# A change to a kernel

A Trainium2 kernel in Tile for eight cores. Each change is traced through the code before it is run; then its result is given, and at the end why.

## The inputs

From the reference program:

~~~python
kernel_name = 'mk_vit_tower_d1_tok_img1024_r4_2ecd1b'
~~~

The reference program's inputs, by name, type and shape, before any split over the cores:

~~~text
x: bfloat16 [32, 96, 96, 3]
L0_tok_W_proj: bfloat16 [256, 768]
L0_tok_b_proj: bfloat16 [256]
L0_tok_pos_emb: bfloat16 [36, 256]
L0_attn_Wq: bfloat16 [256, 256]
L0_attn_Wk: bfloat16 [256, 256]
L0_attn_Wv: bfloat16 [256, 256]
L0_attn_Wo: bfloat16 [256, 256]
L0_ffn_gate_w: bfloat16 [8, 256]
L0_ffn_w1: bfloat16 [8, 256, 704]
L0_ffn_w2: bfloat16 [8, 704, 256]
L0_ffn_w3: bfloat16 [8, 256, 704]
L0_ffn_sw1: bfloat16 [256, 384]
L0_ffn_sw2: bfloat16 [384, 256]
L0_ffn_sw3: bfloat16 [256, 384]
~~~

## The kernel

This version passes the check below. Lines that stand in the diff are not repeated here, as marked.

~~~python
import numpy as np
import ml_dtypes
import concourse.bass as bass
import concourse.tile as tile
from concourse import mybir
from concourse.kernels.custom_comms.mesh import tile_mesh_allgather_device
ACT = mybir.ActivationFunctionType
ALU = mybir.AluOpType
AX = mybir.AxisListType
# ... lines 10 to 33 stand in the diff
    n = p % 64
    blk("MASK")[:, 0:36] = (n[:, None] <= np.arange(36)[None, :]) & (n[:, None] < 36)
    k = np.arange(72)
    blk("TRI")[:72] = (k[:, None] < k[None, :]) - 256.0 * np.eye(72)
    blk("ONE")[:72] = 1.0
    blk("IOTA")[:] = np.repeat(np.arange(64), 4)[None, :] - 256.0
    blk("PAR")[:, 0] = np.where((p // 16) % 2 == 0, 0.25, 0.0)
    blk("PAR")[:, 1] = np.where((p // 16) % 2 == 1, 0.25, 0.0)
    for i in range(2):
# ... lines 43 to 78 stand in the diff
        gn = sp.tile([8, 256], BF, name="gn")
        P.dma_start(out=gn[:], in_=ins["L0_ffn_gate_w"][:, :])
        sw1 = wp.tile([128, 2, 384], BF, name="sw1")
        sw3 = wp.tile([128, 2, 384], BF, name="sw3")
        sw2 = wp.tile([128, 3, 256], BF, name="sw2")
# ... lines 84 to 89 stand in the diff
            b = wp.tile([128, 2, 768], BF, name=f"w3_{e}")
            c = wp.tile([128, 6, 256], BF, name=f"w2_{e}")
            P.memset(a[:, :, 704:768], 0.0)
            P.memset(b[:, :, 704:768], 0.0)
            P.memset(c[64:128, 5, :], 0.0)
            nc.sync.dma_start(out=a[:, :, 0:704], in_=ins["L0_ffn_w1"][e].rearrange("(t p) k -> p t k", p=128))
            nc.sync.dma_start(out=b[:, :, 0:704], in_=ins["L0_ffn_w3"][e].rearrange("(t p) k -> p t k", p=128))
            nc.sync.dma_start(out=c[:, 0:5, :], in_=ins["L0_ffn_w2"][e, 0:640].rearrange("(t p) k -> p t k", p=128))
            nc.sync.dma_start(out=c[0:64, 5, :], in_=ins["L0_ffn_w2"][e, 640:704])
            w1.append(a); w3.append(b); w2.append(c)
        def K(n, rows=slice(0, 128), cols=None):
            lo, hi = C[n]
# ... lines 102 to 132 stand in the diff
            t = ps()
# ... lines 134 to 197 stand in the diff
        dg = sp.tile([128, 2, 72], F32, name="dg")
        V.tensor_scalar(out=ve[:], in0=sm[:, 0:2], scalar1=1e-5, scalar2=None, op0=ALU.add)
# ... lines 200 to 261 stand in the diff
                        im = g * 2 + i
# ... lines 263 to 310 stand in the diff
                T.matmul(lg[0:72, g * 8:(g + 1) * 8], lhsT=h2b[:, k, g * 72:(g + 1) * 72], rhs=gT[:, k, :], start=(k == 0), stop=(k == 1), skip_group_check=True)
# ... lines 312 to 324 stand in the diff
        T.matmul(pq[0:72, 8:16], lhsT=tri, rhs=mk[:, 1, :], start=True, stop=False, skip_group_check=True)
# ... lines 326 to 414 stand in the diff
            a = ps()
            b = ps()
            for w, t in ((w1[e], a), (w3[e], b)):
                for j in range(6):
                    for k in range(2):
                        T.matmul(t[:, j * 64:(j + 1) * 64], lhsT=w[:, k, j * 128:(j + 1) * 128], rhs=xg[:, e // 4, k, e % 4, :], start=(k == 0), stop=(k == 1))
            sg = rp.tile([128, 432], BF, tag="sil", name="sg")
            gg = rp.tile([128, 432], BF, tag="gg", name="gg")
# ... lines 423 to 428 stand in the diff
                for i in range(2):
                    T.matmul(y[i * 64:(i + 1) * 64, 0:256], lhsT=gl[2 * pr + i][:, j * 64:(j + 1) * 64], rhs=w2[2 * pr + i][:, j, :], start=(j == 0), stop=(j == 5), skip_group_check=True)
            S.activation(out=ysb[:, pr, :], in_=y[:, 0:256], func=ACT.Copy, scale=ws[:, pr:pr + 1])
# ... lines 432 to 442 stand in the diff
        nc.sync.dma_start(out=of[:, 0:8, :], in_=ev[:, 0:8, :])
        nc.scalar.dma_start(out=of[:, 8:16, :], in_=ev[:, 8:16, :])
~~~

## The check

Each version is built for the chip and then run in the instruction-level simulator with its race detector on. The run must end, and the outputs must be finite and agree with the reference within bounds. A version can fail by a data race, a semaphore race, a deadlock, NaN or inf, wrong values, a read of memory that it has not written, or a refusal by the build. The simulator fills memory that was never written with NaN and refuses most reads of bytes that still belong to an earlier tile. Tile gives a tile its slot at its first write; tiles of one tag take their slots in the order in which the code first writes them, while other ready work may be reordered; a deadlock over slots is found when the kernel is built.

## Change 1, to the kernel above

~~~diff
--- before.py
+++ after.py
@@ -10,24 +10,21 @@
 BF = mybir.dt.bfloat16
 F32 = mybir.dt.float32
 ALL = ("core_a", "core_b", "hbm")
-_W = dict(ID=128, CC0=256, CC1=256, SEL=144, MASK=64, TRI=72, ONE=72, IOTA=256, PAR=2, SELP=72, C256=1, PAD=1)
-C = {}
+_WA = dict(ID=128)
+_WB = dict(SEL=144, MASK=64, TRI=72, ONE=72, IOTA=256, PAR=2, SELP=72, C256=1, PAD=1)
+C = {"ID": (0, 128)}
 _o = 0
-for _k, _v in _W.items():
+for _k, _v in _WB.items():
     C[_k] = (_o, _o + _v)
     _o += _v
-C_END = _o
+CB_END = _o
 def input_shard_spec():
     return {"x": (ALL, None, None, None)}
 def _consts():
-    c = np.zeros((128, C_END), np.float32)
+    c = np.zeros((128, CB_END), np.float32)
     def blk(n):
         return c[:, C[n][0]:C[n][1]]
     p = np.arange(128)
-    blk("ID")[:] = np.eye(128)
-    cc = np.eye(256) - 1.0 / 256
-    blk("CC0")[:] = cc[:128]
-    blk("CC1")[:] = cc[128:]
     for n in range(36):
         blk("SEL")[n] = (np.arange(144) % 36 == n)
     blk("SEL")[36] = 1.0
@@ -43,36 +40,45 @@
         for n in range(36):
             blk("SELP")[i * 64 + n, i * 36 + n] = 1.0
     blk("C256")[:] = 1.0 / 256
-    return c.astype(ml_dtypes.bfloat16)
+    return np.eye(128).astype(ml_dtypes.bfloat16), c.astype(ml_dtypes.bfloat16)
 def kernel(tc, ins, outs):
     nc = tc.nc
     V, S, P, T = nc.vector, nc.scalar, nc.gpsimd, nc.tensor
     out = outs[0]
-    cdram = nc.inline_tensor(_consts(), name="kconsts")
+    ca, cb_ = _consts()
+    cdA = nc.inline_tensor(ca, name="kconsta")
+    cdB = nc.inline_tensor(cb_, name="kconstb")
     with (
         tc.sbuf_pool(name="wts", bufs=1) as wp,
         tc.sbuf_pool(name="act", bufs=1) as sp,
         tc.sbuf_pool(name="rot", bufs=3) as rp,
         tc.psum_pool(name="hps", bufs=1) as hp,
-        tc.psum_pool(name="ps", bufs=6) as pp,
+        tc.psum_pool(name="ps", bufs=5) as pp,
     ):
         def ps(dt=F32):
             return pp.tile([128, 512 if dt == F32 else 1024], dt, tag="ps", name="ps")
         zer = sp.tile([128, 512], BF, name="zer")
         V.memset(zer[:], 0.0)
+        cst = {}
         wpn = sp.tile([128, 2, 768], BF, name="wpn")
         nc.sync.dma_start(out=wpn[:], in_=ins["L0_tok_W_proj"].rearrange("(t p) k -> p t k", p=128))
-        cst = sp.tile([128, C_END], BF, name="cst")
-        nc.scalar.dma_start(out=cst[:], in_=cdram[:, :])
+        idt = sp.tile([128, 128], BF, name="idt")
+        nc.scalar.dma_start(out=idt[:], in_=cdA[:, :])
         xt = sp.tile([72, 2, 768], BF, name="xt")
         xr = ins["x"].rearrange("b (h p) (w q) c -> w (b h) p (q c)", p=16, q=16)
         for w in (0, 3, 1, 4, 2, 5):
             (nc.sync if w < 3 else P).dma_start(
                 out=xt[(w % 3) * 24:(w % 3) * 24 + 24, w // 3, :].rearrange("a (p q) -> a p q", p=16), in_=xr[w])
         wn = {}
-        for n in "qkvo":
+        for n in "kqvo":
             wn[n] = sp.tile([128, 2, 256], BF, name=f"wn{n}")
-            nc.scalar.dma_start(out=wn[n][:], in_=ins[f"L0_attn_W{n}"].rearrange("(t p) k -> p t k", p=128))
+        cst = sp.tile([128, CB_END], BF, name="cst")
+        ld = lambda n: nc.sync.dma_start(out=wn[n][:], in_=ins[f"L0_attn_W{n}"].rearrange("(t p) k -> p t k", p=128))
+        ld("k")
+        ld("q")
+        ld("v")
+        nc.sync.dma_start(out=cst[:], in_=cdB[:, :])
+        ld("o")
         pos = sp.tile([37, 256], BF, name="pos")
         P.dma_start(out=pos[0:36, :], in_=ins["L0_tok_pos_emb"][:, :])
         P.dma_start(out=pos[36:37, :], in_=ins["L0_tok_b_proj"].rearrange("(a d) -> a d", a=1))
@@ -84,6 +90,16 @@
         nc.sync.dma_start(out=sw1[:], in_=ins["L0_ffn_sw1"].rearrange("(t p) k -> p t k", p=128))
         nc.sync.dma_start(out=sw3[:], in_=ins["L0_ffn_sw3"].rearrange("(t p) k -> p t k", p=128))
         nc.sync.dma_start(out=sw2[:], in_=ins["L0_ffn_sw2"].rearrange("(t p) k -> p t k", p=128))
+        hcb = sp.tile([128, 2, 172], BF, name="hcb")
+        sq1 = sp.tile([128, 2, 172], BF, name="sq1")
+        kT = sp.tile([128, 2, 172], BF, name="kT")
+        aa = sp.tile([128, 4, 8, 64], BF, name="aa")
+        va = sp.tile([128, 2, 16, 17], BF, name="va")
+        onesf = sp.tile([128, 128], F32, name="onesf")
+        orow = sp.tile([1, 256], BF, name="orow")
+        P.memset(aa[:, :, :, 36:64], 0.0)
+        P.memset(va[:, :, :, 16:17], 1.0)
+        P.memset(orow[:], 1.0)
         w1, w3, w2 = [], [], []
         for e in range(8):
             a = wp.tile([128, 2, 768], BF, name=f"w1_{e}")
@@ -102,31 +118,31 @@
             if cols is not None:
                 lo, hi = lo + cols[0], lo + cols[1]
             return cst[rows, lo:hi]
-        ident = K("ID")
+        ident = idt[:, :]
         eps = sp.tile([128, 1], F32, name="eps")
         V.memset(eps[:], 1.0)
         dmy = sp.tile([128, 1], F32, name="dmy")
         S.activation(out=dmy[:], in_=eps[:], func=ACT.Sqrt)
-        onesf = sp.tile([128, 128], F32, name="onesf")
         V.memset(onesf[:], 1.0)
-        hcb = sp.tile([128, 2, 172], BF, name="hcb")
-        sq1 = sp.tile([128, 2, 172], BF, name="sq1")
-        kT = sp.tile([128, 2, 172], BF, name="kT")
-        aa = sp.tile([128, 4, 8, 64], BF, name="aa")
-        va = sp.tile([128, 2, 16, 17], BF, name="va")
         for t in (hcb, sq1, kT):
             V.memset(t[:, :, 144:172], 0.0)
-        V.memset(aa[:, :, :, 36:64], 0.0)
-        V.memset(va[:, :, :, 16:17], 1.0)
-        hT = hp.tile([128, 512], F32, name="hT")
+        hT = [hp.tile([128, 512], F32, name=f"hT{d}") for d in range(2)]
         hN = hp.tile([72, 2, 256], F32, name="hN")
-        T.matmul(hT[:, :], lhsT=zer[:, 0:128], rhs=zer[:, :], start=True, stop=False, skip_group_check=True)
+        mrow = hT[1][0:1, 144:288]
+        T.matmul(hT[0][:, :], lhsT=zer[:, 0:128], rhs=zer[:, :], start=True, stop=False, skip_group_check=True)
+        T.matmul(hT[1][:, :], lhsT=zer[:, 0:128], rhs=zer[:, :], start=True, stop=False, skip_group_check=True)
         T.matmul(hN[:].rearrange("p a b -> p (a b)"), lhsT=zer[:, 0:72], rhs=zer[:, :], start=True, stop=False, skip_group_check=True)
         wm = ps()
         for _ in range(6):
-            T.matmul(wm[:, :], lhsT=zer[:, 0:128], rhs=zer[:, :], start=True, stop=True)
+            T.matmul(wm[:, 0:256], lhsT=zer[:, 0:128], rhs=zer[:, 0:256], start=True, stop=True)
         def acc(o, lhsT, rhs):
             T.matmul(o, lhsT=lhsT, rhs=rhs, start=False, stop=False, skip_group_check=True)
+        cc = sp.tile([128, 2, 256], BF, name="cc")
+        c256 = sp.tile([128, 1], BF, name="c256")
+        V.memset(c256[:], 1.0 / 256)
+        V.memset(cc[:], -1.0 / 256)
+        for e in range(2):
+            V.tensor_scalar(out=cc[:, e, e * 128:(e + 1) * 128], in0=ident, scalar1=-1.0 / 256, scalar2=None, op0=ALU.add)
         wpT = sp.tile([128, 6, 256], BF, name="wpT")
         wpm = sp.tile([128, 8], BF, name="wpm")
         for kk in range(3):
@@ -134,64 +150,62 @@
             for j in range(2):
                 k = kk * 2 + j
                 for e in range(2):
-                    T.matmul(t[:, j * 256:(j + 1) * 256], lhsT=wpn[:, e, k * 128:(k + 1) * 128], rhs=K(f"CC{e}"), start=(e == 0), stop=(e == 1))
+                    T.matmul(t[:, j * 256:(j + 1) * 256], lhsT=wpn[:, e, k * 128:(k + 1) * 128], rhs=cc[:, e, :], start=(e == 0), stop=(e == 1))
             o = wpT[:, kk * 2:kk * 2 + 2, :].rearrange("p a b -> p (a b)")
             if kk == 1:
                 V.tensor_copy(out=o, in_=t[:, :])
             else:
                 S.copy(out=o, in_=t[:, :])
         xT = sp.tile([128, 6, 144], BF, name="xT")
-        t = ps(BF)
-        for g in range(2):
-            for k in range(6):
-                T.transpose(t[:, k * 144 + g * 72:k * 144 + g * 72 + 72], xt[:, g, k * 128:(k + 1) * 128], ident[0:72, 0:72])
         for hf in range(2):
+            t = ps(BF)
+            for g in range(2):
+                for j in range(3):
+                    T.transpose(t[:, j * 144 + g * 72:j * 144 + g * 72 + 72], xt[:, g, (hf * 3 + j) * 128:(hf * 3 + j + 1) * 128], ident[0:72, 0:72])
             o = xT[:, hf * 3:hf * 3 + 3, :].rearrange("p k (a w) -> p k a w", w=6)
-            i = t[:, hf * 432:(hf + 1) * 432].rearrange("p (k w a) -> p k a w", k=3, w=6)
+            i = t[:, 0:432].rearrange("p (k w a) -> p k a w", k=3, w=6)
             if hf == 0:
                 V.tensor_copy(out=o, in_=i)
             else:
                 S.copy(out=o, in_=i)
+        wT = {}
+        for i, n in enumerate("kqv"):
+            wT[n] = sp.tile([128, 2, 256], BF, name=f"wT{n}")
+            t = ps(BF)
+            for k in range(2):
+                for e in range(2):
+                    T.transpose(t[:, k * 256 + e * 128: k * 256 + e * 128 + 128], wn[n][:, e, k * 128:(k + 1) * 128], ident)
+            o = wT[n][:].rearrange("p a b -> p (a b)")
+            if i == 1:
+                S.copy(out=o, in_=t[:, 0:512])
+            else:
+                V.tensor_copy(out=o, in_=t[:, 0:512])
+        for k in range(6):
+            for d in range(2):
+                acc(hT[d][:, 0:144], wpT[:, k, d * 128:(d + 1) * 128], xT[:, k, :])
         psf = sp.tile([37, 1], F32, name="psf")
         posc = sp.tile([37, 256], BF, name="posc")
         posm = sp.tile([37, 1], BF, name="posm")
         V.tensor_reduce(out=psf[:], in_=pos[:], axis=AX.X, op=ALU.add)
         V.tensor_scalar(out=psf[:], in0=psf[:], scalar1=1.0 / 256, scalar2=None, op0=ALU.mult)
         V.tensor_scalar(out=posc[:], in0=pos[:], scalar1=psf[:, 0:1], scalar2=None, op0=ALU.subtract)
-        V.tensor_copy(out=posm[:], in_=psf[:])
         for d in range(2):
-            for k in range(6):
-                acc(hT[:, d * 144:(d + 1) * 144], wpT[:, k, d * 128:(d + 1) * 128], xT[:, k, :])
-            acc(hT[:, d * 144:(d + 1) * 144], posc[:, d * 128:(d + 1) * 128], K("SEL", slice(0, 37)))
-        wT = {}
-        for i, n in enumerate("qkv"):
-            wT[n] = sp.tile([128, 2, 256], BF, name=f"wT{n}")
-            t = ps(BF)
-            for k in range(2):
-                for e in range(2):
-                    T.transpose(t[:, k * 256 + e * 128: k * 256 + e * 128 + 128], wn[n][:, e, k * 128:(k + 1) * 128], ident)
-            o = wT[n][:].rearrange("p a b -> p (a b)")
-            if i == 0:
-                S.copy(out=o, in_=t[:, 0:512])
-            else:
-                V.tensor_copy(out=o, in_=t[:, 0:512])
-        hTv = hT[:, 0:288].rearrange("p (a b) -> p a b", a=2)
-        V.tensor_copy(out=hcb[:, :, 0:144], in_=hTv)
-        S.activation(out=sq1[:, :, 0:144], in_=hTv, func=ACT.Square)
-        tk, tq, tv = ps(), ps(), ps()
+            acc(hT[d][:, 0:144], posc[:, d * 128:(d + 1) * 128], K("SEL", slice(0, 37)))
+        S.copy(out=hcb[:, 0, 0:144], in_=hT[0][:, 0:144])
+        V.tensor_copy(out=hcb[:, 1, 0:144], in_=hT[1][:, 0:144])
+        S.activation(out=sq1[:, 0, 0:144], in_=hcb[:, 0, 0:144], func=ACT.Square)
+        V.tensor_tensor(out=sq1[:, 1, 0:144], in0=hcb[:, 1, 0:144], in1=hcb[:, 1, 0:144], op=ALU.mult)
+        tk, tq = ps(), ps()
         for tt, n in ((tk, "k"), (tq, "q")):
             for d in range(2):
                 for k in range(2):
                     T.matmul(tt[:, d * 144:(d + 1) * 144], lhsT=wT[n][:, k, d * 128:(d + 1) * 128], rhs=hcb[:, k, 0:144], start=(k == 0), stop=(k == 1))
-        sm = ps()
-        for g in range(2):
-            for i in range(2):
-                for k in range(2):
-                    T.matmul(sm[i * 64:(i + 1) * 64, g:g + 1], lhsT=sq1[:, k, (g * 2 + i) * 36:(g * 2 + i) * 36 + 64], rhs=K("C256"), start=(k == 0), stop=(k == 1), skip_group_check=True)
-        for g in range(2):
-            for k in range(2):
-                for i in range(2):
-                    T.matmul(tv[i * 64:(i + 1) * 64, g * 256:(g + 1) * 256], lhsT=hcb[:, k, (g * 2 + i) * 36:(g * 2 + i) * 36 + 64], rhs=wT["v"][:, k, :], start=(k == 0), stop=(k == 1), skip_group_check=True)
+            if n == "k":
+                sm = ps()
+                for g in range(2):
+                    for k in range(2):
+                        for i in range(2):
+                            T.matmul(sm[i * 64:(i + 1) * 64, g:g + 1], lhsT=sq1[:, k, (g * 2 + i) * 36:(g * 2 + i) * 36 + 64], rhs=c256[:], start=(k == 0), stop=(k == 1), skip_group_check=True)
         ve = sp.tile([128, 2], F32, name="ve")
         rc = sp.tile([128, 2], F32, name="rc")
         rn = sp.tile([128, 2], F32, name="rn")
@@ -200,62 +214,40 @@
         V.reciprocal(out=rc[:], in_=ve[:])
         for g in range(2):
             V.tensor_scalar(out=dg[:, g, :], in0=K("SELP"), scalar1=rc[:, g:g + 1], scalar2=None, op0=ALU.mult)
+        qr = sp.tile([128, 2, 2, 144], BF, name="qr")
+        qT = sp.tile([128, 2, 2, 144], BF, name="qT")
+        kr = sp.tile([128, 2, 144], BF, name="kr")
+        parf = sp.tile([128, 2], F32, name="parf")
+        P.tensor_copy(out=parf[:], in_=K("PAR"))
+        tqv = tq[:, 0:288].rearrange("p (a b) -> p a b", a=2)
+        S.copy(out=kr[:].rearrange("p a b -> p (a b)"), in_=tk[:, 0:288])
+        S.activation(out=qr[:, :, 0, :], in_=tqv, func=ACT.Copy, scale=parf[:, 0:1])
         bc = ps()
         for g in range(2):
             T.matmul(bc[:, g * 72:(g + 1) * 72], lhsT=onesf[:], rhs=dg[:, g, :], start=True, stop=True)
+        tv = ps()
+        for g in range(2):
+            for k in range(2):
+                for i in range(2):
+                    T.matmul(tv[i * 64:(i + 1) * 64, g * 256:(g + 1) * 256], lhsT=hcb[:, k, (g * 2 + i) * 36:(g * 2 + i) * 36 + 64], rhs=wT["v"][:, k, :], start=(k == 0), stop=(k == 1), skip_group_check=True)
+        V.tensor_scalar(out=qr[:, :, 1, :], in0=tqv, scalar1=parf[:, 1:2], scalar2=None, op0=ALU.mult)
         rb = sp.tile([128, 144], BF, name="rb")
         S.activation(out=rb[:], in_=bc[:, 0:144], func=ACT.Sqrt)
         S.activation(out=rn[:], in_=rc[:], func=ACT.Sqrt)
-        parf = sp.tile([128, 2], F32, name="parf")
-        V.tensor_copy(out=parf[:], in_=K("PAR"))
-        qr = sp.tile([128, 2, 2, 144], BF, name="qr")
-        qT = sp.tile([128, 2, 2, 144], BF, name="qT")
-        kr = sp.tile([128, 2, 144], BF, name="kr")
-        tqv = tq[:, 0:288].rearrange("p (a b) -> p a b", a=2)
-        S.copy(out=kr[:].rearrange("p a b -> p (a b)"), in_=tk[:, 0:288])
-        S.activation(out=qr[:, :, 0, :], in_=tqv, func=ACT.Copy, scale=parf[:, 0:1])
-        V.tensor_scalar(out=qr[:, :, 1, :], in0=tqv, scalar1=parf[:, 1:2], scalar2=None, op0=ALU.mult)
         V.tensor_tensor(out=kT[:, :, 0:144], in0=kr[:], in1=rb[:].unsqueeze(1).broadcast_to([128, 2, 144]), op=ALU.mult)
         V.tensor_tensor(out=qT[:].rearrange("p a b c -> p (a b) c"), in0=qr[:].rearrange("p a b c -> p (a b) c"),
                         in1=rb[:].unsqueeze(1).broadcast_to([128, 4, 144]), op=ALU.mult)
-        for g in range(2):
-            o = va[:, g, :, 0:16]
-            i = tv[:, g * 256:(g + 1) * 256].rearrange("p (h d) -> p h d", h=16)
-            if g == 0:
-                S.activation(out=o, in_=i, func=ACT.Copy, scale=rn[:, 0:1])
-            else:
-                V.tensor_scalar(out=o, in0=i, scalar1=rn[:, 1:2], scalar2=None, op0=ALU.mult)
-        t = ps()
-        for k in range(6):
-            for e in range(2):
-                T.matmul(t[:, k:k + 1], lhsT=wpn[:, e, k * 128:(k + 1) * 128], rhs=K("C256"), start=(e == 0), stop=(e == 1), skip_group_check=True)
-        t2 = t
-        V.tensor_copy(out=wpm[:, 0:6], in_=t2[:, 0:6])
-        for g in range(2):
+        def hn_x(g):
             for k in range(6):
                 acc(hN[:, g, :], xT[:, k, g * 72:(g + 1) * 72], wpT[:, k, :])
-                acc(hT[0:72, 288 + g:289 + g], xT[:, k, g * 72:(g + 1) * 72], wpm[:, k:k + 1])
             acc(hN[:, g, :], K("SEL", slice(0, 37), (0, 72)), posc[:, :])
-            acc(hT[0:72, 288 + g:289 + g], K("SEL", slice(0, 37), (0, 72)), posm[:, :])
-        woT = sp.tile([128, 2, 256], BF, name="woT")
-        t = ps()
-        for k in range(2):
-            for e in range(2):
-                T.matmul(t[:, k * 256:(k + 1) * 256], lhsT=wn["o"][:, e, k * 128:(k + 1) * 128], rhs=K(f"CC{e}"), start=(e == 0), stop=(e == 1))
-        V.tensor_copy(out=woT[:].rearrange("p a b -> p (a b)"), in_=t[:, :])
-        gT = sp.tile([128, 2, 8], BF, name="gT")
-        t = ps()
-        tb = ps(BF)
-        for k in range(2):
-            T.transpose(tb[:, k * 8:k * 8 + 8], gn[:, k * 128:(k + 1) * 128], ident[0:8, 0:8])
-            for e in range(2):
-                T.matmul(t[:, 64 + k:65 + k], lhsT=wn["o"][:, e, k * 128:(k + 1) * 128], rhs=K("C256"), start=(e == 0), stop=(e == 1), skip_group_check=True)
-        V.tensor_copy(out=gT[:].rearrange("p a b -> p (a b)"), in_=tb[:, 0:16])
-        V.tensor_copy(out=wpm[:, 6:8], in_=t[:, 64:66])
+        hn_x(0)
         sqa = sp.tile([128, 4, 288], BF, name="sqa")
         mk36 = K("MASK", cols=(0, 36)).unsqueeze(1).broadcast_to([128, 8, 36])
+        st = []
         for rg in range(4):
             t = ps()
+            st.append(t)
             for g in range(2):
                 for d in range(2):
                     for i in range(2):
@@ -263,48 +255,73 @@
                         T.matmul(t[i * 64:(i + 1) * 64, (g * 2 + d) * 72:(g * 2 + d + 1) * 72].rearrange("p (a b) -> p a b", a=2),
                                  lhsT=kT[rg * 32:(rg + 1) * 32, d, im * 36:im * 36 + 64],
                                  rhs=qT[rg * 32:(rg + 1) * 32, d, :, im * 36:im * 36 + 36], start=True, stop=True, skip_group_check=True)
-            if rg == 1:
-                V.scalar_tensor_tensor(out=sqa[:, rg, :].rearrange("p (a q) -> p a q", a=8), in0=t[:, 0:288].rearrange("p (a q) -> p a q", a=8),
+        for rg in (0, 3, 1, 2):
+            t = st[rg]
+            v = sqa[:, rg, :].rearrange("p (a q) -> p a q", a=8)
+            if rg == 3:
+                V.scalar_tensor_tensor(out=v, in0=t[:, 0:288].rearrange("p (a q) -> p a q", a=8),
                                        scalar=1.0, in1=mk36, op0=ALU.add, op1=ALU.mult)
-                v = sqa[:, rg, :].rearrange("p (a q) -> p a q", a=8)
                 V.tensor_tensor(out=aa[:, rg, :, 0:36], in0=v, in1=v, op=ALU.mult)
             else:
                 S.activation(out=sqa[:, rg, :], in_=t[:, 0:288], func=ACT.Square, bias=1.0)
-                V.tensor_tensor(out=aa[:, rg, :, 0:36], in0=sqa[:, rg, :].rearrange("p (a q) -> p a q", a=8), in1=mk36, op=ALU.mult)
+                V.tensor_tensor(out=aa[:, rg, :, 0:36], in0=v, in1=mk36, op=ALU.mult)
+            if rg == 0:
+                S.activation(out=va[:, 0, :, 0:16], in_=tv[:, 0:256].rearrange("p (h d) -> p h d", h=16), func=ACT.Copy, scale=rn[:, 0:1])
+                V.tensor_scalar(out=va[:, 1, :, 0:16], in0=tv[:, 256:512].rearrange("p (h d) -> p h d", h=16), scalar1=rn[:, 1:2], scalar2=None, op0=ALU.mult)
+        S.activation(out=dmy[:], in_=sqa[:, 2, 0:1], func=ACT.Silu)
         yv = sp.tile([128, 2, 256], BF, name="yv")
         zz = sp.tile([128, 2, 16], F32, name="zz")
         zr = sp.tile([128, 2, 16], F32, name="zr")
         yT = sp.tile([128, 2, 144], BF, name="yT")
-        ty = ps(BF)
+        ov = []
         for g in range(2):
             o = ps()
-            ov = o[:, 0:272].rearrange("p (h d) -> p h d", h=16)
+            ov.append(o[:, 0:272].rearrange("p (h d) -> p h d", h=16))
             for i in range(2):
                 r = slice(i * 64, (i + 1) * 64)
                 T.matmul(o[r, 0:272], lhsT=K("MASK", r), rhs=va[r, g, :, :].rearrange("p h d -> p (h d)"), start=True, stop=False, skip_group_check=True)
-            for hd in range(16):
-                for i in range(2):
-                    r = slice(i * 64, (i + 1) * 64)
-                    d, rg, par = hd // 8, (hd % 8) // 2, hd % 2
-                    T.matmul(ov[r, hd, :], lhsT=aa[r, rg, g * 4 + d * 2 + par, :], rhs=va[r, g, hd, :],
-                             start=False, stop=True, skip_group_check=True)
-            V.tensor_scalar(out=zz[:, g, :], in0=ov[:, :, 16], scalar1=2e-6, scalar2=None, op0=ALU.add)
+            for rg in (0, 3, 1, 2):
+                for d in range(2):
+                    for par in range(2):
+                        for i in range(2):
+                            r = slice(i * 64, (i + 1) * 64)
+                            hd = d * 8 + rg * 2 + par
+                            T.matmul(ov[g][r, hd, :], lhsT=aa[r, rg, g * 4 + d * 2 + par, :], rhs=va[r, g, hd, :],
+                                     start=False, stop=True, skip_group_check=True)
+        for g in range(2):
+            V.tensor_scalar(out=zz[:, g, :], in0=ov[g][:, :, 16], scalar1=2e-6, scalar2=None, op0=ALU.add)
             V.reciprocal(out=zr[:, g, :], in_=zz[:, g, :])
-            V.tensor_tensor(out=yv[:, g, :].rearrange("p (h d) -> p h d", h=16), in0=ov[:, :, 0:16],
+            V.tensor_tensor(out=yv[:, g, :].rearrange("p (h d) -> p h d", h=16), in0=ov[g][:, :, 0:16],
                             in1=zr[:, g, :].unsqueeze(2).broadcast_to([128, 16, 16]), op=ALU.mult)
+        woT = sp.tile([128, 2, 256], BF, name="woT")
+        t = ps()
+        for k in range(2):
+            for e in range(2):
+                T.matmul(t[:, k * 256:(k + 1) * 256], lhsT=wn["o"][:, e, k * 128:(k + 1) * 128], rhs=cc[:, e, :], start=(e == 0), stop=(e == 1))
+        S.copy(out=woT[:].rearrange("p a b -> p (a b)"), in_=t[:, :])
+        gT = sp.tile([128, 2, 8], BF, name="gT")
+        tb = ps(BF)
+        for k in range(2):
+            T.transpose(tb[:, k * 8:k * 8 + 8], gn[:, k * 128:(k + 1) * 128], ident[0:8, 0:8])
+        S.copy(out=gT[:].rearrange("p a b -> p (a b)"), in_=tb[:, 0:16])
+        hn_x(1)
+        ty = ps(BF)
+        for g in range(2):
             for k in range(2):
                 T.transpose(ty[:, k * 256 + g * 128:k * 256 + g * 128 + 128], yv[:, g, k * 128:(k + 1) * 128], ident)
         S.copy(out=yT[:].rearrange("p k (a b) -> p k a b", a=4), in_=ty[:, 0:512].rearrange("p (k a b) -> p k a b", k=2, a=4)[:, :, :, 0:36])
         for d in range(2):
             for k in range(2):
-                acc(hT[:, d * 144:(d + 1) * 144], woT[:, k, d * 128:(d + 1) * 128], yT[:, k, :])
+                acc(hT[d][:, 0:144], woT[:, k, d * 128:(d + 1) * 128], yT[:, k, :])
+        for g in range(2):
+            for k in range(2):
+                acc(hN[:, g, :], yT[:, k, g * 72:(g + 1) * 72], woT[:, k, :])
         h2b = sp.tile([128, 2, 144], BF, name="h2b")
         sq2 = sp.tile([128, 2, 144], BF, name="sq2")
-        V.tensor_copy(out=h2b[:], in_=hTv)
-        S.activation(out=sq2[:], in_=hTv, func=ACT.Square)
-        for g in range(2):
-            for k in range(2):
-                acc(hN[:, g, :], yT[:, k, g * 72:(g + 1) * 72], woT[:, k, :])
+        S.copy(out=h2b[:, 0, :], in_=hT[0][:, 0:144])
+        V.tensor_copy(out=h2b[:, 1, :], in_=hT[1][:, 0:144])
+        S.activation(out=sq2[:, 0, :], in_=h2b[:, 0, :], func=ACT.Square)
+        V.tensor_tensor(out=sq2[:, 1, :], in0=h2b[:, 1, :], in1=h2b[:, 1, :], op=ALU.mult)
         lg = ps()
         for g in range(2):
             for k in range(2):
@@ -312,13 +329,19 @@
         v2 = ps()
         for g in range(2):
             for k in range(2):
-                T.matmul(v2[0:72, g:g + 1], lhsT=sq2[:, k, g * 72:(g + 1) * 72], rhs=K("C256"), start=(k == 0), stop=(k == 1), skip_group_check=True)
+                T.matmul(v2[0:72, g:g + 1], lhsT=sq2[:, k, g * 72:(g + 1) * 72], rhs=c256[:], start=(k == 0), stop=(k == 1), skip_group_check=True)
+        v2e = sp.tile([72, 2], F32, name="v2e")
+        rs2 = sp.tile([72, 2], F32, name="rs2")
+        rsh = sp.tile([72, 2], F32, name="rsh")
         m8 = sp.tile([72, 2, 8], F32, name="m8")
         mk = sp.tile([72, 2, 8], BF, name="mk")
         lgv = lg[0:72, 0:16].rearrange("p (a b) -> p a b", a=2)
         for g in range(2):
             V.max(out=m8[:, g, :], in_=lgv[:, g, :])
         V.tensor_tensor(out=mk[:], in0=lgv, in1=m8[:, :, 1:2].broadcast_to([72, 2, 8]), op=ALU.is_ge)
+        V.tensor_scalar(out=v2e[:], in0=v2[0:72, 0:2], scalar1=1e-5, scalar2=None, op0=ALU.add)
+        P.tensor_scalar(out=rs2[:], in0=v2e[:], scalar1=-0.5, scalar2=None, op0=ALU.pow)
+        P.tensor_scalar(out=rsh[:], in0=rs2[:], scalar1=0.5, scalar2=None, op0=ALU.mult)
         pq = ps()
         tri, one = K("TRI", slice(0, 72)), K("ONE", slice(0, 72))
         T.matmul(pq[0:72, 0:8], lhsT=tri, rhs=mk[:, 0, :], start=True, stop=True, skip_group_check=True)
@@ -326,89 +349,46 @@
         T.matmul(pq[0:72, 8:16], lhsT=one, rhs=mk[:, 0, :], start=False, stop=True, skip_group_check=True)
         pm = sp.tile([72, 2, 8], BF, name="pm")
         V.tensor_copy(out=pm[:].rearrange("p a b -> p (a b)"), in_=pq[0:72, 0:16])
-        v2e = sp.tile([72, 2], F32, name="v2e")
-        rc2 = sp.tile([72, 2], F32, name="rc2")
-        rs2 = sp.tile([72, 2], F32, name="rs2")
-        rsh = sp.tile([72, 2], F32, name="rsh")
-        V.tensor_scalar(out=v2e[:], in0=v2[0:72, 0:2], scalar1=1e-5, scalar2=None, op0=ALU.add)
-        V.reciprocal(out=rc2[:], in_=v2e[:])
-        S.activation(out=rs2[:], in_=rc2[:], func=ACT.Sqrt)
-        S.activation(out=rsh[:], in_=rc2[:], func=ACT.Sqrt, scale=0.25)
-        S.activation(out=dmy[:], in_=rsh[0:1, 0:1].broadcast_to([1, 1]) if False else eps[:], func=ACT.Silu)
+        lgs = sp.tile([72, 2, 8], F32, name="lgs")
+        V.tensor_tensor(out=lgs[:], in0=lgv, in1=m8[:, :, 0:1].broadcast_to([72, 2, 8]), op=ALU.subtract)
         x2 = sp.tile([72, 2, 256], BF, name="x2")
-        S.activation(out=x2[:, 0, :], in_=hN[:, 0, :], func=ACT.Copy, scale=rs2[:, 0:1])
-        V.tensor_scalar(out=x2[:, 1, :], in0=hN[:, 1, :], scalar1=rs2[:, 1:2], scalar2=None, op0=ALU.mult)
+        for g in range(2):
+            S.activation(out=x2[:, g, :], in_=hN[:, g, :], func=ACT.Copy, scale=rs2[:, g:g + 1])
         oh = sp.tile([72, 2, 2, 64, 4], BF, name="oh")
         io = K("IOTA", slice(0, 72)).rearrange("p (s e) -> p s e", e=4)
-        xg = sp.tile([128, 2, 2, 4, 64], BF, name="xg")
         for hf in range(2):
             for g in range(2):
                 V.tensor_tensor(out=oh[:, hf, g, :, :], in0=pm[:, g, hf * 4:hf * 4 + 4].unsqueeze(1).broadcast_to([72, 64, 4]),
                                 in1=io, op=ALU.is_equal)
-            t = ps()
+        x2T = sp.tile([128, 2, 144], BF, name="x2T")
+        t = ps(BF)
+        for g in range(2):
+            for k in range(2):
+                T.transpose(t[:, k * 144 + g * 72:k * 144 + g * 72 + 72], x2[:, g, k * 128:(k + 1) * 128], ident[0:72, 0:72])
+        S.copy(out=x2T[:].rearrange("p a b -> p (a b)"), in_=t[:, 0:288])
+        xg = sp.tile([128, 2, 2, 4, 64], BF, name="xg")
+        def gather(hf):
             for d in range(2):
+                t = ps()
                 for g in range(2):
-                    T.matmul(t[:, d * 256:(d + 1) * 256], lhsT=x2[:, g, d * 128:(d + 1) * 128], rhs=oh[:, hf, g, :, :].rearrange("p s e -> p (s e)"), start=(g == 0), stop=(g == 1))
-            for d in range(2):
-                i = t[:, d * 256:(d + 1) * 256].rearrange("p (s e) -> p e s", e=4)
+                    T.matmul(t[:, 0:256], lhsT=x2[:, g, d * 128:(d + 1) * 128], rhs=oh[:, hf, g, :, :].rearrange("p s e -> p (s e)"), start=(g == 0), stop=(g == 1))
+                i = t[:, 0:256].rearrange("p (s e) -> p e s", e=4)
                 if d == 0:
                     S.copy(out=xg[:, hf, d, :, :], in_=i)
                 else:
                     V.tensor_copy(out=xg[:, hf, d, :, :], in_=i)
-        x2T = sp.tile([128, 2, 144], BF, name="x2T")
-        t = ps(BF)
-        for g in range(2):
-            for k in range(2):
-                T.transpose(t[:, k * 144 + g * 72:k * 144 + g * 72 + 72], x2[:, g, k * 128:(k + 1) * 128], ident[0:72, 0:72])
-        S.copy(out=x2T[:].rearrange("p a b -> p (a b)"), in_=t[:, 0:288])
-        lgs = sp.tile([72, 2, 8], F32, name="lgs")
-        ex = sp.tile([72, 2, 8], F32, name="ex")
-        th = sp.tile([72, 2, 8], F32, name="th")
-        dn = sp.tile([72, 2, 8], F32, name="dn")
-        sme = sp.tile([72, 2], F32, name="sme")
-        rsm = sp.tile([72, 2], F32, name="rsm")
-        cb = sp.tile([72, 2, 8], BF, name="cb")
-        V.tensor_tensor(out=lgs[:], in0=lgv, in1=m8[:, :, 0:1].broadcast_to([72, 2, 8]), op=ALU.subtract)
-        for g in range(2):
-            S.activation(out=th[:, g, :], in_=lgs[:, g, :], func=ACT.Tanh, scale=rsh[:, g:g + 1])
-        V.tensor_scalar(out=dn[:], in0=th[:], scalar1=-1.0, scalar2=1.0, op0=ALU.mult, op1=ALU.add)
-        V.reciprocal(out=dn[:], in_=dn[:])
-        V.scalar_tensor_tensor(out=ex[:], in0=th[:], scalar=1.0, in1=dn[:], op0=ALU.add, op1=ALU.mult)
-        V.tensor_reduce(out=sme[:], in_=ex[:], axis=AX.X, op=ALU.add)
-        V.reciprocal(out=rsm[:], in_=sme[:])
-        V.tensor_tensor(out=cb[:], in0=ex[:], in1=rsm[:].unsqueeze(2).broadcast_to([72, 2, 8]), op=ALU.mult)
-        ohT = sp.tile([128, 4, 144], BF, name="ohT")
-        t = ps(BF)
-        for p_ in range(4):
-            for g in range(2):
-                for i in range(2):
-                    T.transpose(t[i * 64:(i + 1) * 64, p_ * 144 + g * 72:p_ * 144 + g * 72 + 72],
-                            oh[:, p_ // 2, g, :, (p_ % 2) * 2 + i], ident[0:72, 0:72])
-        V.tensor_copy(out=ohT[:].rearrange("p a b -> p (a b)"), in_=t[:, 0:576])
-        wsp = ps()
-        for e in range(8):
-            for g in range(2):
-                T.matmul(wsp[(e % 2) * 64:(e % 2) * 64 + 64, e // 2:e // 2 + 1], lhsT=oh[:, e // 4, g, :, e % 4], rhs=cb[:, g, e:e + 1], start=(g == 0), stop=(g == 1), skip_group_check=True)
-        ws = sp.tile([128, 4], F32, name="ws")
-        V.tensor_copy(out=ws[:], in_=wsp[:, 0:4])
-        for g in range(2):
-            for k in range(2):
-                acc(hT[0:72, 288 + g:289 + g], yT[:, k, g * 72:(g + 1) * 72], wpm[:, 6 + k:7 + k])
-        mean = sp.tile([72, 2], F32, name="mean")
-        V.tensor_copy(out=mean[:], in_=hT[0:72, 288:290])
-        a = ps()
-        b = ps()
-        for w, t in ((sw1, a), (sw3, b)):
+        gather(0)
+        sa = ps()
+        sb = ps()
+        for w, t in ((sw1, sa), (sw3, sb)):
             for j in range(3):
                 for k in range(2):
                     T.matmul(t[:, j * 144:(j + 1) * 144], lhsT=w[:, k, j * 128:(j + 1) * 128], rhs=x2T[:, k, :], start=(k == 0), stop=(k == 1))
-        sg = rp.tile([128, 432], BF, tag="sil", name="sg")
-        gg = rp.tile([128, 432], BF, tag="gg", name="gg")
-        S.activation(out=sg[:], in_=a[:, 0:432], func=ACT.Silu)
-        V.tensor_tensor(out=gg[:], in0=sg[:], in1=b[:, 0:432], op=ALU.mult)
-        for g in range(2):
-            for j in range(3):
-                acc(hN[:, g, :], gg[:, j * 144 + g * 72:j * 144 + g * 72 + 72], sw2[:, j, :])
+        ssg = rp.tile([128, 432], BF, tag="sil", name="sg")
+        sgg = rp.tile([128, 432], BF, tag="gg", name="gg")
+        S.activation(out=ssg[:], in_=sa[:, 0:432], func=ACT.Silu)
+        V.tensor_tensor(out=sgg[:], in0=ssg[:], in1=sb[:, 0:432], op=ALU.mult)
+        gather(1)
         ysb = sp.tile([128, 4, 256], BF, name="ysb")
         gl = {}
         def ab(e):
@@ -423,6 +403,7 @@
             S.activation(out=sg[:, 0:384], in_=a[:, 0:384], func=ACT.Silu)
             V.tensor_tensor(out=gg[:, 0:384], in0=sg[:, 0:384], in1=b[:, 0:384], op=ALU.mult)
             gl[e] = gg
+        ws = sp.tile([128, 4], F32, name="ws")
         def yy(pr):
             y = ps()
             for j in range(6):
@@ -432,11 +413,60 @@
         def comb(pr):
             for g in range(2):
                 acc(hN[:, g, :], ohT[:, pr, g * 72:(g + 1) * 72], ysb[:, pr, :])
-        ab(0); ab(1); ab(2); yy(0); ab(3); comb(0); ab(4); yy(1); ab(5); comb(1); ab(6); yy(2); ab(7); comb(2); yy(3); comb(3)
+        ab(0)
+        for g in range(2):
+            for j in range(3):
+                acc(hN[:, g, :], sgg[:, j * 144 + g * 72:j * 144 + g * 72 + 72], sw2[:, j, :])
+        ex = sp.tile([72, 2, 8], F32, name="ex")
+        th = sp.tile([72, 2, 8], F32, name="th")
+        dn = sp.tile([72, 2, 8], F32, name="dn")
+        sme = sp.tile([72, 2], F32, name="sme")
+        rsm = sp.tile([72, 2], F32, name="rsm")
+        cb = sp.tile([72, 2, 8], BF, name="cb")
+        for g in range(2):
+            S.activation(out=th[:, g, :], in_=lgs[:, g, :], func=ACT.Tanh, scale=rsh[:, g:g + 1])
+        V.tensor_scalar(out=dn[:], in0=th[:], scalar1=-1.0, scalar2=1.0, op0=ALU.mult, op1=ALU.add)
+        V.reciprocal(out=dn[:], in_=dn[:])
+        V.scalar_tensor_tensor(out=ex[:], in0=th[:], scalar=1.0, in1=dn[:], op0=ALU.add, op1=ALU.mult)
+        V.tensor_reduce(out=sme[:], in_=ex[:], axis=AX.X, op=ALU.add)
+        V.reciprocal(out=rsm[:], in_=sme[:])
+        V.tensor_tensor(out=cb[:], in0=ex[:], in1=rsm[:].unsqueeze(2).broadcast_to([72, 2, 8]), op=ALU.mult)
+        ab(1)
+        ohT = sp.tile([128, 4, 144], BF, name="ohT")
+        t = ps(BF)
+        for p_ in range(4):
+            for g in range(2):
+                for i in range(2):
+                    T.transpose(t[i * 64:(i + 1) * 64, p_ * 144 + g * 72:p_ * 144 + g * 72 + 72],
+                                oh[:, p_ // 2, g, :, (p_ % 2) * 2 + i], ident[0:72, 0:72])
+        V.tensor_copy(out=ohT[:].rearrange("p a b -> p (a b)"), in_=t[:, 0:576])
+        wsp = ps()
+        for e in range(8):
+            for g in range(2):
+                T.matmul(wsp[(e % 2) * 64:(e % 2) * 64 + 64, e // 2:e // 2 + 1], lhsT=oh[:, e // 4, g, :, e % 4], rhs=cb[:, g, e:e + 1], start=(g == 0), stop=(g == 1), skip_group_check=True)
+        V.tensor_copy(out=ws[:], in_=wsp[:, 0:4])
+        t = ps()
+        for k in range(8):
+            for e in range(2):
+                src = wpn[:, e, k * 128:(k + 1) * 128] if k < 6 else wn["o"][:, e, (k - 6) * 128:(k - 5) * 128]
+                T.matmul(t[:, k:k + 1], lhsT=src, rhs=c256[:], start=(e == 0), stop=(e == 1), skip_group_check=True)
+        V.tensor_copy(out=wpm[:], in_=t[:, 0:8])
+        V.tensor_copy(out=posm[:], in_=psf[:])
+        for k in range(6):
+            acc(mrow, wpm[:, k:k + 1], xT[:, k, :])
+        for k in range(2):
+            acc(mrow, wpm[:, 6 + k:7 + k], yT[:, k, :])
+        acc(mrow, posm[:, :], K("SEL", slice(0, 37)))
+        mr = sp.tile([1, 144], BF, name="mr")
+        V.tensor_copy(out=mr[:], in_=mrow)
+        ab(2)
+        yy(0)
+        for g in range(2):
+            acc(hN[:, g, :], mr[:, g * 72:(g + 1) * 72], orow[:, :])
+        ab(3); comb(0); yy(1); ab(4); ab(5); comb(1); yy(2); ab(6); ab(7); comb(2); yy(3); comb(3)
         mine = sp.tile([72, 512], BF, name="mine")
         every = sp.tile([72, 8, 512], BF, name="every")
-        S.activation(out=mine[:, 0:256], in_=hN[:, 0, :], func=ACT.Identity, bias=mean[:, 0:1])
-        V.tensor_scalar(out=mine[:, 256:512], in0=hN[:, 1, :], scalar1=mean[:, 1:2], scalar2=None, op0=ALU.add)
+        S.copy(out=mine[:], in_=hN[:].rearrange("p a b -> p (a b)"))
         tile_mesh_allgather_device(tc, every[:], mine[:], "R p f -> S p R f", replica_groups=[list(range(8))])
         of = out.rearrange("b n d -> (b n) d").rearrange("(r p) d -> p r d", p=72)
         ev = every[:].rearrange("p r (g d) -> p (r g) d", g=2)
~~~

### Trace

1. Hunks in order.
 - Constants: `_W` becomes `_WB`; ID goes to its own array, CC0/CC1 are dropped.
 - PSUM: `ps` falls from 6 to 5 slots. `hT` becomes two tiles.
 - Loads: `idt` and `cst` load separately, in a new queue order.
 - Memsets: `aa`, `va` and `orow` are set on `P`. `cc` and `c256` are built on `V`.
 - Projection: transposes of `xt` use two tiles; `wT` moves earlier.
 - Attention: `sm`, `tq`, `bc`, `tv` are reordered. Scores use four tiles in `st`; `ov` becomes a list; `woT`, `gT`, `hn_x(1)` move.
 - Norm 2: `pow` runs on `P`.
 - MoE: `gather(hf)`, the shared expert, softmax, `ohT`, `ws` are reordered.
 - Mean: it becomes a row `mrow`, added to `hN` through `mr` and `orow`. The final cast is one `S.copy`.

2. Constants. The widths 144+64+72+72+256+2+72+1+1 sum to 684, and both `c` and `cst` use `CB_END`. `blk("ID")` and `blk("CC..")` are gone from `_consts`. No `K("CC..")` or `K("C256")` read survives in the diff, and `ident` is `idt[:, :]`. The temporary `cst = {}` is replaced by the tile before the first `K` call. Closed.

3. `cc`: is it the old centring matrix? The memset gives -1/256 everywhere, then block e, columns e*128 to e*128+128, becomes identity - 1/256. Row p of half e stands for row e*128+p, so the diagonal is right. 255/256 has eight significant bits, exact in bf16. The two writes overlap on `V` and Tile orders them. `c256` is 1/256, as `K("C256")` was.

4. PSUM space. `hT0`, `hT1` and `hN` (512 fp32 columns each) take three banks and `ps` takes five: eight in all, the number the Trainium skill's PSUM page gives. The names `hT0` and `hT1` differ, as `wn{n}` tiles already do in a pool with bufs=1, so each has its own slot.

5. Does the five-slot pool deadlock? First writes: `wm`, three `wpT` tiles, two `xT` tiles, three `wT` tiles, all drained at once (`wm` has no reader). Then tk, sm, tq, bc, tv: five tiles. The first `st` tile needs a release. sm is freed by `ve`, tk by `kr`, tq by both `qr` writes, bc by `rb`; none of those readers needs an `st` tile. The `st` tiles take four slots and tv keeps the fifth. The reader of tv stands after rg=0 in the second loop and needs only `rn`, from `rc`. `ov[0]` then waits for `va` and a slot freed by tv or `st`. All four `st` tiles have readers that need no later tile. `ov[0]`, `ov[1]`, then woT's t, tb, ty: at most five with prompt release. No cycle.

6. Later tiles: lg, v2, pq live together; lg ends at `lgs`, v2 at `v2e`, pq at `pm`. The transpose tile, gather tiles, sa and sb follow, each with a reader that needs no later tile. The `ab` and `yy` calls hold a, b and y. No cycle.

7. Rotating tags with three slots. `gg`: sgg, gl0, gl1, then gl2 wants sgg's slot, and the `acc(hN..., sgg...)` reads stand after `ab(0)`. gl3 wants gl0's slot, freed by `yy(0)`, which precedes `ab(3)`. gl4 takes gl1's. gl5 wants gl2's, and `yy(1)` stands before `ab(4)`. gl6 wants gl3's, freed there too. gl7 wants gl4's, freed by `yy(2)` before `ab(6)`. Every release precedes its demand. `sil` is read at once.

8. Accumulation bits. `hT[0]`, `hT[1]` and `hN` each get a full 512-column zero matmul with start=True, so the written columns hold 0 with bits set. `mrow` is `hT[1][0:1, 144:288]`, inside that area, and no other start touches the bank. The skill's PSUM page says a start clears only its own bank and quadrants. For `sm`, at g=0: k=0 i=0 starts partitions 0-63, k=0 i=1 starts 64-127, then k=1 adds to both. g=1 clears bits of finished columns only. In the new t for `wpm`, groups close before the next column starts. Each `ov` tile begins with two mask starts on separate halves, then only start=False writes. Closed.

9. Indices. `xT`: t has columns j*144+g*72+(w%3)*24+a = j*144+w*24+a, matched by the view (k w a) with 3*6*24=432. The first half covers k 0-2, the second 3-5. Scores: `hd = d*8+rg*2+par`; for d=0 rg=0 par=0 it is 0, for d=1 rg=1 par=0 it is 10, and for d=1 rg=3 par=1 it is 15. The aa row g*4+d*2+par matches score column (g*2+d)*72+par*36. `gather(1)` writes xg[:,1], read only from e=4 on.

10. Unwritten reads. The widest window is 3*36+64=172 in hcb, sq1 and kT, whose 144:172 is still set by `V`. The 36:64 of `aa` and column 16 of `va` are set on `P` under the same tiles, and Tile orders those writes before the matmuls. `orow` is fully set. `ohT` and `ws` are written before `yy(0)` and `comb(0)`; the closures are called after those assignments. `posm`, `psf` and all eight columns of `wpm` are written before the `mrow` group.

11. Mean row. lhsT wpm[:,k:k+1] is [128,1] and xT[:,k,:] is [128,144], giving [1,144]. yT adds k=6,7, and posm[37,1] with SEL[37,144] adds position and bias. This equals the old column form, transposed. Adding mr[1,72] by orow[1,256] to hN broadcasts each token's mean over 256 channels. Is it too early for x2? x2 reads hN in earlier code, after both `hn_x` calls and the yT additions; shared and mean additions come later, and Tile orders the write after that read. Rounding `mr` to bf16 costs about one part in 512 of the mean, and the output is bf16 anyway.

12. Norms. Squares now come from bf16 hcb and h2b, a small relative difference. `rs2` = (v+1e-5)^-0.5 equals sqrt of the reciprocal, and rsh is half of it, equal to sqrt(rc/4). v is a mean of squares, so the base is positive.

13. Engine legality. `P` reads v2e, rs2 and K("PAR"), all SBUF; the PSUM read of v2 stays on `V`. Whether `ALU.pow` is accepted on this engine, the Trainium skill does not say; no printed line speaks against it. `P` to `P` through rs2 gets Tile's wait. `V.tensor_tensor` on sgg, yv and lgs has one PSUM input each. Squares on `V` take two SBUF inputs from partition 0. K=1 and M=1 matmuls start at partition 0. The Silu warm-up reads sqa[:,2,0:1], written by the rg=2 Square.

14. Forecast. No fault follows from the printed lines. The riskiest new access is the late `mrow` accumulation in the bank of `hT[1]`, closed by the full-bank zero matmul on `hT[1]` and the absence of another start there. The tight slot count around tv is closed by its reader needing only `rn`. What remains is acceptance of `pow` on `P`, and small rounding shifts near routing ties. A pass is expected.

Verdict before the run: it passes the check (chance of passing: 84 in 100).

### Result

The version was refused by the build.

~~~text
AssertionError: tensor_scalar on nc.gpsimd: op0=pow and op1=bypass must each be one of bypass, add, subtract, mult, max, min, is_equal, is_gt, is_ge, is_le, is_lt, the Pool engine's TENSOR_SCALAR op set (neuron-cc: NCC_IXCG966 "Instruction engine check failed (Pool)"; a bit-vector op pair is a Vector-engine-only form there, NCC_IBIR766). not_equal and the bit-vector ops run on nc.vector.tensor_scalar; divide, pow, mod and abs_max on neither engine's tensor_scalar
~~~

## Why change 1 failed

Another version passed the same check. Against the failing version:

~~~diff
--- before.py
+++ after.py
@@ -100,6 +100,8 @@
         P.memset(aa[:, :, :, 36:64], 0.0)
         P.memset(va[:, :, :, 16:17], 1.0)
         P.memset(orow[:], 1.0)
+        mhalf = sp.tile([128, 2], F32, name="mhalf")
+        P.memset(mhalf[:], -0.5)
         w1, w3, w2 = [], [], []
         for e in range(8):
             a = wp.tile([128, 2, 768], BF, name=f"w1_{e}")
@@ -340,7 +342,7 @@
             V.max(out=m8[:, g, :], in_=lgv[:, g, :])
         V.tensor_tensor(out=mk[:], in0=lgv, in1=m8[:, :, 1:2].broadcast_to([72, 2, 8]), op=ALU.is_ge)
         V.tensor_scalar(out=v2e[:], in0=v2[0:72, 0:2], scalar1=1e-5, scalar2=None, op0=ALU.add)
-        P.tensor_scalar(out=rs2[:], in0=v2e[:], scalar1=-0.5, scalar2=None, op0=ALU.pow)
+        P.tensor_tensor(out=rs2[:], in0=v2e[:], in1=mhalf[0:72, :], op=ALU.pow)
         P.tensor_scalar(out=rsh[:], in0=rs2[:], scalar1=0.5, scalar2=None, op0=ALU.mult)
         pq = ps()
         tri, one = K("TRI", slice(0, 72)), K("ONE", slice(0, 72))
~~~

The message names the instruction. Change 1 adds `P.tensor_scalar(out=rs2[:], in0=v2e[:], scalar1=-0.5, scalar2=None, op0=ALU.pow)`, where `P` is `nc.gpsimd`. The builder's check compares `op0=pow` with the Pool engine's TENSOR_SCALAR set (bypass, add, subtract, mult, max, min and comparisons), finds it missing and raises the assertion, so no program is made. The deciding rule comes from the message. The next line, `P.tensor_scalar(out=rsh[:], ... op0=ALU.mult)`, uses a listed operation and stands unchanged in the passing version.

Before the change, the same quantity came from `V.reciprocal(out=rc2[:], in_=v2e[:])` and `S.activation(out=rs2[:], in_=rc2[:], func=ACT.Sqrt)`, so no pow was issued there.

The repair fills `mhalf`, [128, 2] F32, with -0.5 through `P.memset(mhalf[:], -0.5)` and calls `P.tensor_tensor(out=rs2[:], in0=v2e[:], in1=mhalf[0:72, :], op=ALU.pow)`. The operands are [72, 2] each and the value is the same power -0.5. The instruction form changes, which removes the refused operation rather than hiding it; the passing run shows that the build accepts pow in that form.

The trace in hindsight. Step 13 went wrong. It stated that the skill does not say whether `ALU.pow` is accepted on this engine, then added "no printed line speaks against it" and went on without settling it. It asked whether the engine accepts `ALU.pow`, not whether this instruction form does on that engine. The printed line joins `P.tensor_scalar` with `op0=ALU.pow`, and the old code had reached the same value through `V.reciprocal` and `ACT.Sqrt`; the pair was new in the change and could be singled out before the run, though its refusal needed knowledge of the Pool set. Step 14 kept it only as a remainder beside rounding and forecast a pass.

Step 4 says `hN` has "512 fp32 columns"; it is [72, 2, 256], which is 512 per partition, so the eight-bank sum holds. Step 11 calls the rounding of `mr` "about one part in 512"; with bf16's eight significant bits the half step lies between one part in 512 and one part in 256 of the value, so the step understates the bound, without bearing on this result. The named riskiest access, `mrow`, was no fault: the passing version keeps it.

To carry over. When a change moves arithmetic to `nc.gpsimd`, check each operation against the set allowed for that exact instruction form: the message rules out `pow` in `tensor_scalar` on both the Pool and the Vector engine, while Pool `tensor_tensor` with `pow` built here.
